# A change to a kernel

A Trainium2 kernel in Tile. Each change is traced through the code before it is run; then its result is given, and at the end why.

## The inputs

From the reference program:

~~~python
kernel_name = 'mk_adj_resnorm_d4_adj_64_a9a1d7'
~~~

The reference program's inputs, by name, type and shape:

~~~text
x: float32 [8, 2048, 64]
adj: float32 [2048, 2048]
L0_gnn_embedding: float32 [2048, 16]
L0_gnn_weight: float32 [16, 3, 64, 64]
L0_gnn_bias: float32 [16, 64]
L1_gnn_net_params: float32 [8192]
L2_gnn_weight_self: float32 [64, 64]
L2_gnn_weight_neighbor: float32 [64, 64]
L2_gnn_bias: float32 [64]
L3_gnn_weight: float32 [320, 64]
L3_gnn_bias: float32 [64]
~~~

## The kernel

This version passes the check below.

~~~python
from contextlib import ExitStack
import concourse.bass as bass
import concourse.tile as tile
from concourse import mybir
from concourse.bass import ts
from concourse.masks import make_identity
from concourse._compat import with_exitstack
F32 = mybir.dt.float32
AF = mybir.ActivationFunctionType
ALU = mybir.AluOpType
AX = mybir.AxisListType
PSUM = bass.MemoryType.PSUM
DRAM = bass.MemoryType.DRAM
P = 128
EPS = 1e-5
GW = 512
TG = GW // P
A11, A12, A22, S1, S2, S3, S4 = range(7)
DONE = (0, 3, 2, 1)
class Pump:
    def __init__(self):
        self.jobs = []
        self.later = []
        self.rate = 1
        self.gate = None
        self.owed = 0
    def add(self, gen):
        self.jobs.append(gen)
    def defer(self, gen, gap, gap2=None, need=True):
        self.later.append([gap, gap if gap2 is None else gap2, gen, need, True])
    def mark(self):
        self.gate = self.jobs[-1] if self.jobs else None
    def pass_mark(self):
        while self.gate in self.jobs:
            self.step(1)
        self.flush(False)
    def flush(self, all=True):
        for job in list(self.later):
            if all or job[3]:
                for _ in job[2]:
                    pass
                self.later.remove(job)
    def tick(self, idle=False):
        for job in list(self.later):
            job[0] -= 0.5 if idle and job[4] else 1
            if job[0] <= 0:
                job[0], job[4] = job[1], False
                if next(job[2], "done") == "done":
                    self.later.remove(job)
    def step(self, n=1):
        self.owed += n
        n, self.owed = int(self.owed), self.owed - int(self.owed)
        while n > 0 and (self.jobs or self.later):
            try:
                idle = not self.jobs
                if not idle:
                    next(self.jobs[0])
                n -= 1
                self.tick(idle)
            except StopIteration:
                self.jobs.pop(0)
    def drain(self):
        while self.jobs:
            self.step(1)
        self.flush()
@with_exitstack
def kernel_body(
    ctx: ExitStack,
    tc: tile.TileContext,
    x: bass.AP,
    xT: bass.AP,
    slices: bass.AP,
    blocks: bass.AP,
    emb: bass.AP,
    embT: bass.AP,
    w_l0: bass.AP,
    b_l0: bass.AP,
    w_l1: bass.AP,
    w_self: bass.AP,
    w_neigh: bass.AP,
    b_l2: bass.AP,
    w_l3: bass.AP,
    b_l3: bass.AP,
    out: bass.AP,
):
    nc = tc.nc
    N = x.shape[0] * x.shape[1]
    BF = x.shape[2]
    D = emb.shape[2]
    F = b_l0.shape[1]
    B = BF // F
    NT = N // P
    NG = N // GW
    NP = B // 2
    DH = D // 2
    RING = 4
    BLK = TG * GW
    big = ctx.enter_context(tc.tile_pool(name="big", bufs=1))
    const = ctx.enter_context(tc.tile_pool(name="const", bufs=1))
    small = ctx.enter_context(tc.tile_pool(name="small", bufs=1))
    ring = ctx.enter_context(tc.tile_pool(name="ring", bufs=RING))
    ring2 = None
    sums = ctx.enter_context(tc.tile_pool(name="sums", bufs=1))
    dram = ctx.enter_context(tc.tile_pool(name="dram", bufs=1, space=DRAM))
    t1T = dram.tile([NP, P, N], F32, tag="t1T", name="t1T")
    pump = Pump()
    first = ExitStack()
    xy = big.tile([P, NT, 2, BF], F32, tag="xy", name="xy")
    comb = [dram.tile([8, P, BLK], F32, tag=f"comb{q}", name=f"comb{q}") for q in range(7)]
    def slice_chunk(ns, j, parts=1):
        a = ring.tile([P, TG, NG, P], F32, tag="a", name="a")
        for c in range(parts):
            m = ts(c, TG // parts)
            nc.sync.dma_start(a[:, m], slices[ns, j][:, m])
        return a
    chunks = {}
    chunks[0, 0] = slice_chunk(0, 0, TG)
    for t in range(TG):
        nc.scalar.dma_start(xy[:, t, 0, :], x[:, t, :])
    for j in range(1, NG):
        tq = slice(j * TG, (j + 1) * TG)
        nc.sync.dma_start(xy[:, tq, 0, :], x[:, tq, :])
        chunks[0, j] = slice_chunk(0, j)
    ident = const.tile([P, P], F32, tag="ident", name="ident")
    make_identity(nc, ident)
    W1A, W1B, W2N, W2S, W3X, W3A, W3AA = range(7)
    wd = const.tile([P, 7, P], F32, tag="wd", name="wd")
    w3o = const.tile([P, 2, F], F32, tag="w3o", name="w3o")
    w2o = const.tile([P, 2, F], F32, tag="w2o", name="w2o")
    b2 = const.tile([P, F], F32, tag="b2", name="b2")
    b3 = const.tile([P, F], F32, tag="b3", name="b3")
    def xcol(slot, t, p):
        return xy[:, t, slot, ts(p, 2 * F)]
    loads = 0
    banks = 0
    p_mm2 = None
    def load(q, s):
        nonlocal loads
        loads += 1
        pool = ring2 if ring2 is not None and loads > RING and loads % (RING + 3) > RING else ring
        a = pool.tile([P, TG, TG, P], F32, tag="a", name="a")
        if q in (A11, A12, A22) and s < 4:
            i, j = {A11: (0, 0), A12: (0, 2), A22: (2, 2)}[q]
            nc.sync.dma_start(a, blocks[i + s // 2, j + s % 2])
        else:
            nc.sync.dma_start(a, comb[q][s].rearrange("p (n m c) -> p n m c", n=TG, m=TG))
        return a
    def product(src, feature, between=None, rate=1, own=None, pin=False):
        def quarter(h, c):
            return xy[:, h * NT // 2 : (h + 1) * NT // 2, src, c * 4 * F : (c + 1) * 4 * F]
        def add(out, a, b, op=ALU.add):
            nc.vector.tensor_tensor(out, a, b, op)
            return out
        def new_t():
            return sums.tile([P, NT // 2, 4 * F], F32, tag="T", name="T", bufs=3)
        def new_c():
            return sums.tile([P, 4, GW], F32, tag="C", name="C", bufs=4)
        def inner(q, b, finish, early=None):
            b11, b12, b21, b22 = (
                b[:, hm * TG : (hm + 1) * TG, ts(hc, 2 * F)] for hm in range(2) for hc in range(2)
            )
            def new():
                return sums.tile([P, TG, 2 * F], F32, tag="t", name="t", bufs=5)
            t1 = add(new(), b12, b11, ALU.subtract)
            t2 = add(new(), b22, t1, ALU.subtract)
            t3 = add(new(), b22, b12, ALU.subtract)
            t4 = add(new(), b21, t2, ALU.subtract)
            def mul(ps, s, xb, start, stop=True):
                a = load(q, s)
                for m in range(TG):
                    nc.tensor.matmul(
                        ps, xb[:, m, :], a[:, :, m, :], start=(start and m == 0),
                        stop=(m == TG - 1), skip_group_check=True,
                    )
                pump.step(pump.rate)
            def bank(n):
                nonlocal banks
                banks += 1
                pool = p_mm if p_mm2 is None or banks % 3 else p_mm2
                return pool.tile([P, GW], F32, tag="mm", name=f"mm{n}")
            pa, pb = bank("a"), bank("b")
            mul(pa, 0, b11, True)
            p1 = sums.tile([P, GW], F32, tag="p1", name="p1")
            nc.scalar.copy(p1, pa)
            if early is not None:
                early(2, p1)
            mul(pb, 5, t2, True)
            u2 = add(sums.tile([P, GW], F32, tag="u2", name="u2"), pb, p1)
            if early is not None:
                early(1, u2)
            mul(pa, 1, b21, False)
            finish(0, pa, None)
            mul(pb, 6, t3, False)
            u3 = add(sums.tile([P, GW], F32, tag="u3", name="u3"), pb, p1)
            if early is not None:
                early(3, u3)
            pc = bank("c")
            mul(pc, 4, t1, True)
            finish(3, pc, u3)
            mul(pb, 3, t4, False)
            finish(2, pb, p1)
            mul(pc, 7, b22, False)
            finish(1, pc, u2)
        def fresh(c):
            def finish(blk, ps, plus):
                if plus is None:
                    nc.scalar.copy(c[:, blk, :], ps)
                else:
                    add(c[:, blk, :], ps, plus)
            return finish,
        def onto(c, base, give=None, then=None):
            def early(blk, plus):
                add(c[:, blk, :], base[:, blk, :], plus)
            def finish(blk, ps, plus):
                add(c[:, blk, :], ps, (base if plus is None else c)[:, blk, :])
                if give is not None:
                    hand_over(c, *give, blk)
                if then is not None:
                    then(blk)
            return finish, early
        def hand_over(c, ih, ch, blk):
            pump.add(feature(2 * ih + blk // 2, 2 * ch + blk % 2, c[:, blk, :]))
        def prior(ih, ch):
            if own is not None:
                for blk in DONE:
                    pump.add(own(2 * ih + blk // 2, 2 * ch + blk % 2))
        b11, b12, b21, b22 = (quarter(h, c) for h in range(2) for c in range(2))
        pump.pass_mark()
        u, v = new_c(), new_c()
        t1 = new_t()
        sub = nc.vector.tensor_tensor(t1, b12, b11, ALU.subtract)
        if pin:
            tc.keep_in_program_order(sub)
        inner(A11, b11, *fresh(u))
        inner(S1, t1, *fresh(v))
        pump.drain()
        pump.rate = rate
        if between is not None:
            between()
        t2 = new_t()
        sub = nc.vector.tensor_tensor(t2, b22, t1, ALU.subtract)
        if pin:
            tc.keep_in_program_order(sub)
        prior(0, 0)
        c = new_c()
        inner(A12, b21, *onto(c, u, (0, 0)))
        t3 = new_t()
        sub = nc.vector.tensor_tensor(t3, b22, b12, ALU.subtract)
        if pin:
            tc.keep_in_program_order(sub)
        t4 = add(new_t(), b21, t2, ALU.subtract)
        prior(0, 1)
        prior(1, 0)
        c = new_c()
        inner(S2, t2, *onto(u, u, then=lambda blk: add(c[:, blk], u[:, blk], v[:, blk])))
        inner(S4, b22, *onto(c, c, (0, 1)))
        pump.mark()
        prior(1, 1)
        def last(blk):
            add(v[:, blk], v[:, blk], u[:, blk])
            hand_over(v, 1, 1, blk)
        inner(S3, t3, *onto(u, u, then=last))
        inner(A22, t4, *onto(u, u, (1, 0)))
    def to_nodes(dst, pool, tiles, p, hT):
        pt = pool.tile([P, TG, P], F32, tag="pt", name="pt_n")
        for k in range(TG):
            nc.tensor.transpose(pt[:, k, :], hT[:, ts(k, P)], ident)
        nc.scalar.copy(xy[:, tiles, dst, ts(p, 2 * F)], pt)
    def layernorm(i, p0, n, slot, mean=False, store=False, pool_sq=False):
        cols = slice(p0 * 2 * F, (p0 + n) * 2 * F)
        tiles = slice(i * TG, (i + 1) * TG)
        shape = [P, TG, 2 * n, F]
        v = xy[:, tiles, slot, cols].rearrange("p t (b f) -> p t b f", f=F)
        def new(tag, shape=shape[:3], bufs=1):
            return small.tile(shape, F32, tag=f"{tag}{n}", name=tag, bufs=bufs)
        if mean:
            sm = new("sm")
            nc.vector.tensor_reduce(sm, v, AX.X, ALU.add)
            nc.vector.scalar_tensor_tensor(
                v, sm.unsqueeze(3).to_broadcast(shape), -1.0 / F, v, ALU.mult, ALU.add
            )
        if n == 1:
            sq = sums.tile([P, TG, 2, F], F32, tag="t", name="sq1", bufs=5)
        else:
            sq = small.tile([P, TG, 4, F], F32, tag="sq", name="sq")
        if pool_sq:
            nc.gpsimd.tensor_tensor(sq, v, v, ALU.mult)
        else:
            nc.scalar.activation(sq, v, AF.Square)
        yield
        ss = new("ss")
        tc.keep_in_program_order(nc.vector.tensor_reduce(ss, sq, AX.X, ALU.add))
        nc.vector.tensor_scalar(ss, ss, 1.0 / F, EPS, ALU.mult, ALU.add)
        rs = new("rs")
        nc.vector.reciprocal(rs, ss)
        nc.scalar.activation(rs, rs, AF.Sqrt)
        nw = new("nw")
        nc.vector.tensor_tensor(nw, rs, rs, ALU.mult)
        nc.vector.scalar_tensor_tensor(nw, nw, -0.5, ss, ALU.mult, ALU.mult)
        nc.vector.scalar_tensor_tensor(rs, nw, 1.5, rs, ALU.add, ALU.mult)
        nc.vector.tensor_tensor(v, v, rs.unsqueeze(3).to_broadcast(shape), ALU.mult)
        if store:
            for k in range(n):
                nc.sync.dma_start(out[:, p0 + k, tiles], xy[:, tiles, slot, ts(p0 + k, 2 * F)])
        yield
    def then(feature, slot, single=(), gap=0, after=None, **kw):
        seen = set()
        def both(i, p, hT):
            yield from feature(i, p, hT)
            seen.add((i, p))
            if (i // 2, p // 2) in single:
                yield from layernorm(i, p, 1, slot, **kw)
            elif (i, p ^ 1) in seen:
                norm = layernorm(i, p - p % 2, 2, slot, **kw)
                if gap:
                    pump.defer(norm, gap, need=i < NG // 2)
                else:
                    yield from norm
                if after is not None:
                    for k in range(2):
                        pump.defer(after(i, p - p % 2 + k), 4 + k, 2, i < NG // 2)
        return both
    if True:
        l0 = first.enter_context(tc.tile_pool(name="l0", bufs=1))
        e_sb = l0.tile([P, NT, D], F32, tag="e_sb", name="e_sb")
        nc.gpsimd.dma_start(e_sb, emb)
        wn = l0.tile([P, 3, D, F], F32, tag="wn", name="wn")
        def center(w, half=slice(0, P)):
            shape = list(w.shape)
            m = small.tile([P, shape[1]], F32, tag="wm", name="wm")[half]
            nc.vector.tensor_reduce(m, w, AX.X, ALU.add)
            nc.vector.scalar_tensor_tensor(
                w, m.unsqueeze(2).to_broadcast(shape), -1.0 / F, w, ALU.mult, ALU.add
            )
        def load_weights():
            for k in range(2):
                nc.sync.dma_start(wn[k * F : (k + 1) * F], w_l0.rearrange("n i d o -> i n d o"))
            nc.gpsimd.memset(wd, 0.0)
            w3 = l0.tile([P, 5, F], F32, tag="s", name="w3", bufs=2)
            for k in range(2):
                half = slice(k * F, (k + 1) * F)
                for i, src in ((W1A, w_l1[0]), (W1B, w_l1[1]), (W2N, w_neigh), (W2S, w_self)):
                    nc.sync.dma_start(wd[half, i, half], src)
                nc.sync.dma_start(w3[half], w_l3.rearrange("(k i) o -> i k o", i=F))
            nc.sync.dma_start(b2, b_l2.to_broadcast([P, F]))
            nc.sync.dma_start(b3, b_l3.to_broadcast([P, F]))
            return w3
        def sum_weights(w3):
            nc.vector.tensor_tensor(wn[:, 0], wn[:, 0], wn[:, 2], ALU.subtract)
            nc.vector.tensor_scalar(wn[:, 2], wn[:, 2], 2.0, None, ALU.mult)
            for k in range(2):
                half = slice(k * F, (k + 1) * F)
                nc.vector.tensor_tensor(wd[half, W3A, half], w3[half, 1], w3[half, 3], ALU.add)
                nc.vector.tensor_tensor(w3[half, 2], w3[half, 2], w3[half, 4], ALU.add)
                nc.vector.tensor_tensor(wd[half, W3X, half], w3[half, 0], w3[half, 2], ALU.subtract)
                nc.vector.tensor_scalar(wd[half, W3AA, half], w3[half, 2], 2.0, None, ALU.mult)
            for k in range(2):
                half = slice(k * F, (k + 1) * F)
                center(wd[half, W2N:, half], half)
            for w in (W2S, W3X):
                nc.vector.tensor_tensor(wd[:, w, :], wd[:, w, :], ident, ALU.add)
            center(wn.rearrange("p n d o -> p (n d) o"))
            for k in range(2):
                half = slice(k * F, (k + 1) * F)
                for n, w in enumerate((W3A, W3X)):
                    nc.vector.tensor_copy(w3o[half, n], wd[half, w, half])
                for n, w in enumerate((W2N, W2S)):
                    nc.vector.tensor_copy(w2o[half, n], wd[half, w, half])
            center(b2.unsqueeze(1))
            center(b3.unsqueeze(1))
        def prepare(ns, ch):
            ch = [c.rearrange("p m i n -> p i m n") for c in ch]
            def add(out, a, b, op=ALU.add):
                nc.vector.tensor_tensor(out, a, b, op)
            def kept(tag, shape, bufs):
                s = sums.tile([P, *shape, GW], F32, tag=tag, name="s" + ("i" if tag == "C" else "o"), bufs=bufs)
                n = "ab"[: len(shape)]
                return s, s.rearrange(f"p {' '.join(n)} (m n) -> p {' '.join(n)} m n", m=TG)
            def keep(q, s0, src):
                dst = comb[q][s0 : s0 + src.shape[1]].rearrange("s p (n c) -> p s n c", n=TG)
                nc.gpsimd.dma_start(dst[:, :, ns], src)
            def inner(q, q00, q01, q10, q11):
                flat, s = kept("C", (4,), 4)
                add(s[:, 0], q10, q11)
                add(s[:, 1], s[:, 0], q00, ALU.subtract)
                add(s[:, 2], q00, q10, ALU.subtract)
                add(s[:, 3], q01, s[:, 1], ALU.subtract)
                keep(q, 4, flat)
            def raw(I, J):
                return [ch[2 * J + b][:, 2 * I + a] for a in range(2) for b in range(2)]
            def outer(a, b, op):
                flat, s = kept("T", (2, 2), 3)
                for c in range(2):
                    add(s[:, :, c], a(c), b(c), op)
                return flat
            def rq(I, J):
                return lambda c: ch[2 * J + c][:, 2 * I : 2 * I + 2]
            def sq(s):
                return lambda c: s[:, :, c].rearrange("p a (m n) -> p a m n", m=TG)
            def put(q, s):
                flat = s.rearrange("p a b c -> p (a b) c")
                keep(q, 0, flat[:, :2])
                keep(q, 3, flat[:, 3:])
                inner(q, *(flat[:, k].rearrange("p (m n) -> p m n", m=TG) for k in range(4)))
            inner(A11, *raw(0, 0))
            inner(A12, *raw(0, 1))
            inner(A22, *raw(1, 1))
            s1 = outer(rq(1, 0), rq(1, 1), ALU.add)
            put(S1, s1)
            s2 = outer(sq(s1), rq(0, 0), ALU.subtract)
            put(S2, s2)
            s4 = outer(rq(0, 1), sq(s2), ALU.subtract)
            put(S4, s4)
            s3 = outer(rq(0, 0), rq(1, 0), ALU.subtract)
            put(S3, s3)
        with tc.tile_pool(name="p_n", bufs=4, space=PSUM) as p_n, tc.tile_pool(
            name="p_tn", bufs=2, space=PSUM
        ) as p_tn, tc.tile_pool(name="p_b", bufs=1, space=PSUM) as p_b:
            rise = p_tn.tile([P, TG, P], F32, tag="pt", name="rise")
            for k in range(8):
                nc.tensor.matmul(rise[:, k % TG, :], ident, ident, start=True, stop=True)
            bias0 = sums.tile([D, F], F32, tag="p1", name="bias0")
            nc.scalar.dma_start(bias0, b_l0)
            pb = p_b.tile([P, NT, F], F32, tag="pb", name="pb")
            eT = [l0.tile([D, GW], F32, tag="xT" if g < 2 else "tT", name="eT", bufs=2) for g in range(NG)]
            for g in range(NG):
                nc.scalar.dma_start(eT[g], embT[:, ts(g, GW)])
            def biases():
                for t in range(NT):
                    tc.keep_in_program_order(nc.tensor.matmul(
                        pb[:, t, :], eT[t // TG][:, ts(t % TG, P)], bias0, start=True, stop=True
                    ))
                    if t % TG == TG - 1:
                        yield
            for ns in range(TG):
                tiles = slice(ns, NT, TG)
                ps = [p_n.tile([P, GW], F32, tag="mm", name="ps_n") for p in range(NP)]
                ch = [chunks.pop((ns, j)) for j in range(NG)]
                prepare(ns, ch)
                if ns == 1:
                    sum_weights(w3)
                for j in range(NG):
                    steps = [(p, m) for p in range(NP) for m in range(TG)]
                    if ns == 0 and j == 0:
                        steps = [(p, m) for m in range(TG) for p in range(NP)]
                    for k, (p, m) in enumerate(steps):
                        mm = nc.tensor.matmul(
                            ps[p],
                            xcol(0, TG * j + m, p),
                            ch[j][:, m],
                            start=(j == 0 and m == 0),
                            stop=(j == NG - 1 and m == TG - 1),
                            skip_group_check=True,
                        )
                        if ns == j == k == 0:
                            tc.keep_in_program_order(mm)
                        if k % TG == TG - 1:
                            pump.step()
                    if ns == TG - 1:
                        v = xy[:, j * TG : (j + 1) * TG, 0, :].rearrange("p t (b f) -> p t b f", f=F)
                        bias = pb[:, j * TG : (j + 1) * TG, :].unsqueeze(2).to_broadcast([P, TG, B, F])
                        nc.vector.tensor_tensor(v, v, bias, ALU.add)
                        sm = small.tile([P, TG, B], F32, tag="xm", name="xm")
                        nc.vector.tensor_reduce(sm, v, AX.X, ALU.add)
                        nc.vector.scalar_tensor_tensor(
                            v, sm.unsqueeze(3).to_broadcast([P, TG, B, F]), -1.0 / F, v, ALU.mult, ALU.add
                        )
                for p in range(NP):
                    hT = sums.tile([P, GW], F32, tag=f"u{2 + p % 2}", name="hT")
                    nc.scalar.copy(hT, ps[p])
                    nc.sync.dma_start(
                        t1T[p].rearrange("f (i n c) -> f i n c", i=NG, n=TG)[:, :, ns],
                        hT.rearrange("f (i c) -> f i c", i=NG),
                    )
                    def back(p=p, hT=hT, tiles=tiles):
                        to_nodes(1, p_tn, tiles, p, hT)
                        yield
                    pump.add(back())
                if ns + 1 < TG:
                    for j in range(NG):
                        chunks[ns + 1, j] = slice_chunk(ns + 1, j)
                if ns == 0:
                    w3 = load_weights()
                    pump.add(biases())
            pump.drain()
        p_mm = ctx.enter_context(tc.tile_pool(name="p_mm", bufs=2, space=PSUM))
        if True:
            p_y = first.enter_context(tc.tile_pool(name="p_y", bufs=3, space=PSUM))
            order = [
                (2 * ih + k // 2, 2 * ch + k % 2)
                for ih, ch in ((0, 0), (0, 1), (1, 1), (1, 0)) for k in DONE
            ]
            fetched = {}
            def fetch(k):
                if k < len(order):
                    i, p = order[k]
                    fetched[i, p] = [l0.tile([P, GW], F32, tag=n, name=n, bufs=2) for n in ("xT", "tT")]
                    for tile_, src in zip(fetched[i, p], (xT, t1T)):
                        nc.sync.dma_start(tile_, src[p][:, ts(i, GW)])
            def feature0(g, p, hT):
                if (g, p) == order[0]:
                    fetch(0)
                fetch(order.index((g, p)) + 1)
                terms = fetched.pop((g, p)) + [hT]
                for k in range(TG):
                    t = g * TG + k
                    acc = xy[:, t, 0, ts(p, 2 * F)].rearrange("p (b f) -> p b f", f=F)
                    s = l0.tile([P, DH, 2, F], F32, tag="s", name="s", bufs=2)
                    for h in range(2):
                        y = p_y.tile([P, 2, DH * F], F32, tag="y", name="y")
                        for n in range(3):
                            for b in range(2):
                                half = slice(b * F, (b + 1) * F)
                                nc.tensor.matmul(
                                    y[:, b, :], terms[n][half, ts(k, P)],
                                    wn[half, n, h * DH : (h + 1) * DH, :],
                                    start=(n == 0), stop=(n == 2),
                                )
                        for d in range(DH):
                            e = e_sb[:, t, h * DH + d : h * DH + d + 1]
                            if h == 0:
                                nc.vector.scalar_tensor_tensor(
                                    acc, y[:, :, ts(d, F)], e, acc, ALU.mult, ALU.add
                                )
                            else:
                                nc.scalar.activation(s[:, d], y[:, :, ts(d, F)], AF.Copy, scale=e)
                        if h == 0:
                            yield
                    n = DH // 2
                    while n:
                        nc.gpsimd.tensor_tensor(s[:, :n], s[:, :n], s[:, n : 2 * n], ALU.add)
                        n //= 2
                    nc.gpsimd.tensor_tensor(acc, acc, s[:, 0], ALU.add)
                    yield
            product(1, then(feature0, 0, gap=4, pool_sq=True), rate=4)
    late = p_z = None
    def to_late():
        nonlocal late, p_z, p_mm2, ring2, loads
        first.close()
        late = ctx.enter_context(tc.tile_pool(name="late", bufs=1))
        ring2 = ctx.enter_context(tc.tile_pool(name="ring2", bufs=3))
        loads = 0
        p_mm2 = ctx.enter_context(tc.tile_pool(name="p_mm2", bufs=1, space=PSUM))
        p_z = ctx.enter_context(tc.tile_pool(name="p_z", bufs=5, space=PSUM))
    def pair_transposed(g, p, slot):
        pt = p_z.tile([P, GW], F32, tag="z", name="pt2")
        for k in range(TG):
            nc.tensor.transpose(pt[:, ts(k, P)], xy[:, g * TG + k, slot, ts(p, 2 * F)], ident)
        xT = late.tile([P, GW], F32, tag="xT", name="xT", bufs=2)
        nc.scalar.copy(xT, pt)
        return xT
    def project(terms):
        z = p_z.tile([P, TG, P], F32, tag="z", name="z")
        for k in range(TG):
            for n, (aT, w) in enumerate(terms):
                nc.tensor.matmul(
                    z[:, k, :], aT[:, ts(k, P)], wd[:, w, :],
                    start=(n == 0), stop=(n == len(terms) - 1),
                )
        return z
    def part(g, p, slot):
        return xy[:, g * TG : (g + 1) * TG, slot, ts(p, 2 * F)]
    def feature1a(g, p, hT):
        nc.scalar.activation(part(g, p, 1), project([(hT, W1A)]), AF.Relu)
        yield
    def feature1b(g, p, hT):
        z = project([(hT, W1B)])
        nc.vector.scalar_tensor_tensor(part(g, p, 0), z, 0.0, part(g, p, 0), ALU.max, ALU.add)
        yield
    product(0, feature1a, to_late, pin=True)
    def both_terms(src, w, b):
        def own(g, p):
            xT = pair_transposed(g, p, src)
            yield
            z = [p_z.tile([P, TG, 2, F], F32, tag="z", name="z2") for _ in range(2)]
            for k in range(TG):
                for n in range(2):
                    half = slice(n * F, (n + 1) * F)
                    nc.tensor.matmul(z[n][:, k], xT[half, ts(k, P)], w[half], start=True, stop=True)
            tiles = slice(g * TG, (g + 1) * TG)
            for n in range(2):
                cols = ts(2 * p + n, F)
                nc.scalar.copy(xy[:, tiles, 0, cols], z[n][:, :, 0])
                nc.vector.tensor_tensor(
                    xy[:, tiles, 1, cols], z[n][:, :, 1],
                    b.unsqueeze(1).to_broadcast([P, TG, F]), ALU.add,
                )
            yield
        return own
    def onto_rest(g, p, hT):
        pt = p_z.tile([P, TG, P], F32, tag="z", name="pt3")
        for k in range(TG):
            nc.tensor.transpose(pt[:, k, :], hT[:, ts(k, P)], ident)
        nc.vector.tensor_tensor(part(g, p, 1), pt, part(g, p, 1), ALU.add)
        yield
    product(1, then(feature1b, 0, mean=True, after=both_terms(0, w2o, b2)), rate=2)
    product(0, then(onto_rest, 1))
    def feature3(g, p, hT):
        nc.vector.tensor_tensor(part(g, p, 0), project([(hT, W3AA)]), part(g, p, 0), ALU.add)
        yield
    product(1, feature3, own=both_terms(1, w3o, b3), rate=2)
    product(0, then(onto_rest, 1, single=[(1, 0)], store=True), rate=2)
    pump.drain()
def kernel(
    x, adj, L0_gnn_embedding, L0_gnn_weight, L0_gnn_bias, L1_gnn_net_params,
    L2_gnn_weight_self, L2_gnn_weight_neighbor, L2_gnn_bias, L3_gnn_weight, L3_gnn_bias,
):
    import numpy as np
    import concourse.bacc as bacc
    from concourse.bass_utils import run_bass_kernel_spmd
    x = np.asarray(x)
    B, N, F = x.shape
    cut = np.asarray(adj).reshape(4, 4, 128, 4, 4, 128)
    layout = [
        ("x", x.transpose(1, 0, 2).reshape(N // 128, 128, B * F).transpose(1, 0, 2)),
        ("xT", x.transpose(0, 2, 1).reshape(B // 2, 2 * F, N)),
        ("slices", cut.transpose(1, 3, 5, 4, 0, 2)),
        ("blocks", cut.transpose(0, 3, 5, 1, 4, 2)),
        ("emb", np.asarray(L0_gnn_embedding).reshape(N // 128, 128, -1).transpose(1, 0, 2)),
        ("embT", np.asarray(L0_gnn_embedding).T),
        ("w_l0", np.asarray(L0_gnn_weight).transpose(1, 2, 0, 3)),
        ("b_l0", np.asarray(L0_gnn_bias)),
        ("w_l1", np.asarray(L1_gnn_net_params).reshape(2, F, F)),
        ("w_self", np.asarray(L2_gnn_weight_self)),
        ("w_neigh", np.asarray(L2_gnn_weight_neighbor)),
        ("b_l2", np.asarray(L2_gnn_bias).reshape(1, F)),
        ("w_l3", np.asarray(L3_gnn_weight)),
        ("b_l3", np.asarray(L3_gnn_bias).reshape(1, F)),
    ]
    nc = bacc.Bacc("TRN2", target_bir_lowering=False, num_devices=1)
    arrays, args = {}, []
    for name, a in layout:
        a = np.ascontiguousarray(a)
        arrays[f"in_{name}"] = a
        args.append(
            nc.dram_tensor(f"in_{name}", a.shape, mybir.dt.from_np(a.dtype), kind="ExternalInput").ap()
        )
    args.append(nc.dram_tensor("out", (128, B // 2, N // 128, 2 * F), F32, kind="ExternalOutput").ap())
    with tile.TileContext(nc) as tc:
        kernel_body(tc, *args)
    r = run_bass_kernel_spmd(nc, [arrays], core_ids=[0])
    o = np.asarray(r.results[0]["out"])
    return np.ascontiguousarray(
        o.reshape(128, B // 2, N // 128, 2, F).transpose(1, 3, 2, 0, 4).reshape(B, N, F)
    )
~~~

## The check

Each version is built for the chip and then run in the instruction-level simulator with its race detector on. The run must end, and the outputs must be finite and agree with the reference within bounds. A version can fail by a data race, a semaphore race, a deadlock, NaN or inf, wrong values, a read of memory that it has not written, or a refusal by the build. The simulator fills memory that was never written with NaN and refuses most reads of bytes that still belong to an earlier tile. Tile gives a tile its slot at its first write; tiles of one tag take their slots in the order in which the code first writes them, while other ready work may be reordered; a deadlock over slots is found when the kernel is built. The race detector takes semaphore waits and drains, with what follows from them, as order. Queue order serves between TensorE's matmuls and transposes, except in the row-tile case below; on another engine it does not order a compute instruction's write after an earlier compute instruction's read, whatever the distance. It also counts as data races, when nothing orders them, two engines on one PSUM bank and 32-partition quadrant, reads included; two matmuls from different row tiles of one tiling mode into one bank and quadrant; and two Pool instructions in which different Q7 cores both read or both write the same 16 partitions, the cores being counted from each operand's start partition. A wait on an engine's compute instruction covers its earlier compute instructions. Most reads of SBUF or PSUM bytes last written under another tensor's name are refused, padding included.

## Change 1, to the kernel above

~~~diff
--- before.py
+++ after.py
@@ -322,8 +322,6 @@
         return both
     if True:
         l0 = first.enter_context(tc.tile_pool(name="l0", bufs=1))
-        e_sb = l0.tile([P, NT, D], F32, tag="e_sb", name="e_sb")
-        nc.gpsimd.dma_start(e_sb, emb)
         wn = l0.tile([P, 3, D, F], F32, tag="wn", name="wn")
         def center(w, half=slice(0, P)):
             shape = list(w.shape)
@@ -336,7 +334,7 @@
             for k in range(2):
                 nc.sync.dma_start(wn[k * F : (k + 1) * F], w_l0.rearrange("n i d o -> i n d o"))
             nc.gpsimd.memset(wd, 0.0)
-            w3 = l0.tile([P, 5, F], F32, tag="s", name="w3", bufs=2)
+            w3 = sums.tile([P, 5, F], F32, tag="t", name="w3", bufs=5)
             for k in range(2):
                 half = slice(k * F, (k + 1) * F)
                 for i, src in ((W1A, w_l1[0]), (W1B, w_l1[1]), (W2N, w_neigh), (W2S, w_self)):
@@ -368,7 +366,7 @@
                     nc.vector.tensor_copy(w2o[half, n], wd[half, w, half])
             center(b2.unsqueeze(1))
             center(b3.unsqueeze(1))
-        def prepare(ns, ch):
+        def prepare(ns, ch, outers):
             ch = [c.rearrange("p m i n -> p i m n") for c in ch]
             def add(out, a, b, op=ALU.add):
                 nc.vector.tensor_tensor(out, a, b, op)
@@ -402,46 +400,86 @@
                 keep(q, 0, flat[:, :2])
                 keep(q, 3, flat[:, 3:])
                 inner(q, *(flat[:, k].rearrange("p (m n) -> p m n", m=TG) for k in range(4)))
+            outers[S1] = s1 = outer(rq(1, 0), rq(1, 1), ALU.add)
+            outers[S2] = s2 = outer(sq(s1), rq(0, 0), ALU.subtract)
             inner(A11, *raw(0, 0))
+            outers[S3] = s3 = outer(rq(0, 0), rq(1, 0), ALU.subtract)
+            yield
+            put(S1, s1)
+            yield
+            put(S2, s2)
+            outers[S4] = s4 = outer(rq(0, 1), sq(s2), ALU.subtract)
             inner(A12, *raw(0, 1))
             inner(A22, *raw(1, 1))
-            s1 = outer(rq(1, 0), rq(1, 1), ALU.add)
-            put(S1, s1)
-            s2 = outer(sq(s1), rq(0, 0), ALU.subtract)
-            put(S2, s2)
-            s4 = outer(rq(0, 1), sq(s2), ALU.subtract)
+            yield
+            put(S3, s3)
             put(S4, s4)
-            s3 = outer(rq(0, 0), rq(1, 0), ALU.subtract)
-            put(S3, s3)
+            yield
         with tc.tile_pool(name="p_n", bufs=4, space=PSUM) as p_n, tc.tile_pool(
             name="p_tn", bufs=2, space=PSUM
-        ) as p_tn, tc.tile_pool(name="p_b", bufs=1, space=PSUM) as p_b:
+        ) as p_tn, tc.tile_pool(name="p_b", bufs=1, space=PSUM) as p_b, tc.tile_pool(
+            name="xs", bufs=1
+        ) as xs:
             rise = p_tn.tile([P, TG, P], F32, tag="pt", name="rise")
             for k in range(8):
                 nc.tensor.matmul(rise[:, k % TG, :], ident, ident, start=True, stop=True)
-            bias0 = sums.tile([D, F], F32, tag="p1", name="bias0")
-            nc.scalar.dma_start(bias0, b_l0)
+            bias0 = small.tile([P, F], F32, tag="bias0", name="bias0")
+            for k in range(2):
+                nc.scalar.dma_start(bias0[k * F : k * F + D], b_l0)
             pb = p_b.tile([P, NT, F], F32, tag="pb", name="pb")
-            eT = [l0.tile([D, GW], F32, tag="xT" if g < 2 else "tT", name="eT", bufs=2) for g in range(NG)]
+            e_tile = small.tile([P, TG, 4, F], F32, tag="sq", name="eT").rearrange("p t b f -> p (t b f)")
+            eT = [e_tile[g % 2 * F : g % 2 * F + D, ts(g // 2, GW)] for g in range(NG)]
             for g in range(NG):
                 nc.scalar.dma_start(eT[g], embT[:, ts(g, GW)])
             def biases():
                 for t in range(NT):
+                    g = t // TG
                     tc.keep_in_program_order(nc.tensor.matmul(
-                        pb[:, t, :], eT[t // TG][:, ts(t % TG, P)], bias0, start=True, stop=True
+                        pb[:, t, :], eT[g][:, ts(t % TG, P)], bias0[g % 2 * F : g % 2 * F + D],
+                        start=True, stop=True,
                     ))
                     if t % TG == TG - 1:
                         yield
-            for ns in range(TG):
-                tiles = slice(ns, NT, TG)
-                ps = [p_n.tile([P, GW], F32, tag="mm", name="ps_n") for p in range(NP)]
-                ch = [chunks.pop((ns, j)) for j in range(NG)]
-                prepare(ns, ch)
-                if ns == 1:
-                    sum_weights(w3)
+            def xq(h, c):
+                v = xy[:, h * NT // 2 : (h + 1) * NT // 2, 0, c * 4 * F : (c + 1) * 4 * F]
+                return v.rearrange("p (t h) c -> p t h c", h=2)
+            T = [
+                xy[:, 2:NT:TG, 1, :].rearrange("p t (h c) -> p t h c", h=2),
+                xs.tile([P, NT // 4, 2, 4 * F], F32, tag="T2", name="T2"),
+                xy[:, 3:NT:TG, 1, :].rearrange("p t (h c) -> p t h c", h=2),
+                xs.tile([P, NT // 4, 2, 4 * F], F32, tag="T4", name="T4"),
+            ]
+            def sums_of_x():
+                sub = ALU.subtract
+                nc.vector.tensor_tensor(T[0], xq(0, 1), xq(0, 0), sub)
+                nc.vector.tensor_tensor(T[1], xq(1, 1), T[0], sub)
+                nc.vector.tensor_tensor(T[2], xq(1, 1), xq(0, 1), sub)
+                nc.vector.tensor_tensor(T[3], xq(1, 0), T[1], sub)
+            def join_bias(h, c):
+                v = xq(h, c).rearrange("p t h (b f) -> p (t h) b f", f=F)
+                bias = pb[:, h * NT // 2 : (h + 1) * NT // 2, :].unsqueeze(2)
+                nc.vector.tensor_tensor(v, v, bias.to_broadcast([P, NT // 2, B // 2, F]), ALU.add)
+            def load_chunks(ns, *js):
+                if ns < TG:
+                    for j in js:
+                        chunks[ns, j] = slice_chunk(ns, j)
+            def bank():
+                return p_n.tile([P, GW], F32, tag="mm", name="ps_n")
+            def keep_t1(ns, p, hT):
+                nc.sync.dma_start(
+                    t1T[p].rearrange("f (i n c) -> f i n c", i=NG, n=TG)[:, :, ns],
+                    hT.rearrange("f (i c) -> f i c", i=NG),
+                )
+            def new_h():
+                return sums.tile([P, GW], F32, tag="t", name="hT", bufs=5)
+            def back(ns, p, hT):
+                to_nodes(1, p_tn, slice(ns, NT, TG), p, hT)
+                yield
+            def plain_slice(ns, ch):
+                ps = [bank() for p in range(NP)]
                 for j in range(NG):
                     steps = [(p, m) for p in range(NP) for m in range(TG)]
-                    if ns == 0 and j == 0:
+                    if j == 0:
                         steps = [(p, m) for m in range(TG) for p in range(NP)]
                     for k, (p, m) in enumerate(steps):
                         mm = nc.tensor.matmul(
@@ -452,40 +490,118 @@
                             stop=(j == NG - 1 and m == TG - 1),
                             skip_group_check=True,
                         )
-                        if ns == j == k == 0:
+                        if j == k == 0:
                             tc.keep_in_program_order(mm)
-                        if k % TG == TG - 1:
-                            pump.step()
-                    if ns == TG - 1:
-                        v = xy[:, j * TG : (j + 1) * TG, 0, :].rearrange("p t (b f) -> p t b f", f=F)
-                        bias = pb[:, j * TG : (j + 1) * TG, :].unsqueeze(2).to_broadcast([P, TG, B, F])
-                        nc.vector.tensor_tensor(v, v, bias, ALU.add)
-                        sm = small.tile([P, TG, B], F32, tag="xm", name="xm")
-                        nc.vector.tensor_reduce(sm, v, AX.X, ALU.add)
-                        nc.vector.scalar_tensor_tensor(
-                            v, sm.unsqueeze(3).to_broadcast([P, TG, B, F]), -1.0 / F, v, ALU.mult, ALU.add
+                hT = [new_h() for p in range(NP)]
+                for p in range(NP):
+                    nc.scalar.copy(hT[p], ps[p])
+                return hT
+            def fast_slice(ns, ch, held):
+                outers = {}
+                parts = prepare(ns, ch, outers)
+                def raw(I, J):
+                    return lambda j, m: ch[2 * J + j][:, m, 2 * I : 2 * I + 2]
+                def summed(q):
+                    return lambda j, m: outers[q][:, :, j, ts(m, P)]
+                def x_of(h, c):
+                    return lambda k, p: xcol(0, h * NT // 2 + k, 2 * c + p)
+                def t_of(n):
+                    return lambda k, p: T[n - 1][:, k // 2, k % 2, ts(p, 2 * F)]
+                def mul(ps, a, b, start=True):
+                    for p in range(2):
+                        for k in range(NT // 2):
+                            nc.tensor.matmul(
+                                ps[:, ts(p, GW // 2)], b(k, p), a(k // TG, k % TG),
+                                start=(start and p == k == 0), stop=(k == NT // 2 - 1),
+                                skip_group_check=True,
+                            )
+                        pump.step()
+                    return ps
+                hT = {}
+                def done(blk, ps, plus):
+                    ih, c = blk // 2, blk % 2
+                    for p in range(2):
+                        if 2 * c + p not in hT:
+                            hT[2 * c + p] = new_h()
+                        nc.vector.tensor_tensor(
+                            hT[2 * c + p][:, ts(ih, GW // 2)], ps[:, ts(p, GW // 2)],
+                            plus[:, ts(p, GW // 2)], ALU.add,
                         )
-                for p in range(NP):
-                    hT = sums.tile([P, GW], F32, tag=f"u{2 + p % 2}", name="hT")
-                    nc.scalar.copy(hT, ps[p])
-                    nc.sync.dma_start(
-                        t1T[p].rearrange("f (i n c) -> f i n c", i=NG, n=TG)[:, :, ns],
-                        hT.rearrange("f (i c) -> f i c", i=NG),
-                    )
-                    def back(p=p, hT=hT, tiles=tiles):
-                        to_nodes(1, p_tn, tiles, p, hT)
-                        yield
-                    pump.add(back())
-                if ns + 1 < TG:
-                    for j in range(NG):
-                        chunks[ns + 1, j] = slice_chunk(ns + 1, j)
+                def plus(tag, a, b):
+                    u = sums.tile([P, GW], F32, tag=tag, name=tag)
+                    nc.vector.tensor_tensor(u, a, b, ALU.add)
+                    return u
+                next(parts)
+                pa = mul(bank(), raw(0, 0), x_of(0, 0))
+                p1 = sums.tile([P, GW], F32, tag="p1", name="p1")
+                nc.scalar.copy(p1, pa)
+                load_chunks(ns + 1, 0, 1)
+                next(parts)
+                p2 = mul(bank(), raw(0, 1), x_of(1, 0))
+                if ns == TG - 1:
+                    join_bias(0, 1)
+                    join_bias(0, 0)
+                pc = mul(bank(), summed(S1), t_of(1))
+                for job in held:
+                    pump.add(back(*job))
+                next(parts)
+                pb_ = mul(bank(), summed(S2), t_of(2))
+                u2 = plus("u2", pb_, p1)
+                done(0, p2, p1)
+                pd = mul(bank(), raw(1, 1), t_of(4))
+                load_chunks(ns + 1, 2, 3)
+                nc.vector.tensor_tensor(u2, pc, u2, ALU.add)
+                next(parts)
+                if ns == TG - 1:
+                    join_bias(1, 0)
+                mul(pb_, summed(S3), t_of(3), start=False)
+                u3 = plus("u3", pb_, p1)
+                done(3, pc, u3)
+                done(2, pd, u3)
+                pe = mul(bank(), summed(S4), x_of(1, 1))
+                done(1, pe, u2)
+                return [hT[p] for p in range(NP)]
+            for ns in range(TG):
+                ch = [chunks.pop((ns, j)) for j in range(NG)]
                 if ns == 0:
+                    for n, _ in enumerate(prepare(ns, ch, {})):
+                        if n == 1:
+                            sums_of_x()
+                    hT = plain_slice(ns, ch)
+                    load_chunks(1, *range(NG))
                     w3 = load_weights()
                     pump.add(biases())
+                else:
+                    if ns == 1:
+                        sum_weights(w3)
+                    hT = fast_slice(ns, ch, held)
+                for p in range(NP):
+                    keep_t1(ns, p, hT[p])
+                held = []
+                for p in range(NP):
+                    if ns == TG - 2:
+                        held.append((ns, p, hT[p]))
+                    else:
+                        pump.add(back(ns, p, hT[p]))
+            join_bias(1, 1)
             pump.drain()
+        def centered(h, c):
+            v = xy[:, h * NT // 2 : (h + 1) * NT // 2, 0, c * 4 * F : (c + 1) * 4 * F]
+            v = v.rearrange("p t (b f) -> p t b f", f=F)
+            sm = small.tile([P, NT // 2, B // 2], F32, tag="xm", name="xm")
+            nc.vector.tensor_reduce(sm, v, AX.X, ALU.add)
+            yield
+            sm = sm.unsqueeze(3).to_broadcast([P, NT // 2, B // 2, F])
+            nc.vector.scalar_tensor_tensor(v, sm, -1.0 / F, v, ALU.mult, ALU.add)
+            yield
+        for h, c in ((0, 0), (0, 1), (1, 1), (1, 0)):
+            pump.add(centered(h, c))
         p_mm = ctx.enter_context(tc.tile_pool(name="p_mm", bufs=2, space=PSUM))
         if True:
             p_y = first.enter_context(tc.tile_pool(name="p_y", bufs=3, space=PSUM))
+            l0y = first.enter_context(tc.tile_pool(name="l0y", bufs=1))
+            e_sb = l0y.tile([P, NT, D], F32, tag="e_sb", name="e_sb")
+            nc.gpsimd.dma_start(e_sb, emb)
             order = [
                 (2 * ih + k // 2, 2 * ch + k % 2)
                 for ih, ch in ((0, 0), (0, 1), (1, 1), (1, 0)) for k in DONE
@@ -494,7 +610,7 @@
             def fetch(k):
                 if k < len(order):
                     i, p = order[k]
-                    fetched[i, p] = [l0.tile([P, GW], F32, tag=n, name=n, bufs=2) for n in ("xT", "tT")]
+                    fetched[i, p] = [l0y.tile([P, GW], F32, tag=n, name=n, bufs=2) for n in ("xT", "tT")]
                     for tile_, src in zip(fetched[i, p], (xT, t1T)):
                         nc.sync.dma_start(tile_, src[p][:, ts(i, GW)])
             def feature0(g, p, hT):
@@ -505,7 +621,7 @@
                 for k in range(TG):
                     t = g * TG + k
                     acc = xy[:, t, 0, ts(p, 2 * F)].rearrange("p (b f) -> p b f", f=F)
-                    s = l0.tile([P, DH, 2, F], F32, tag="s", name="s", bufs=2)
+                    s = l0y.tile([P, DH, 2, F], F32, tag="s", name="s", bufs=2)
                     for h in range(2):
                         y = p_y.tile([P, 2, DH * F], F32, tag="y", name="y")
                         for n in range(3):
~~~

### Trace

1. The hunks, in order.
- `e_sb` leaves `l0`; it reappears in `l0y` after the PSUM block.
- `w3` moves to `sums`, tag "t", bufs=5.
- `prepare` becomes a generator with four yields; order of "T" (bufs=3) and "C" (bufs=4) tiles changes.
- New pool `xs` (T2, T4); `bias0` becomes [P, F], loaded at partitions 0 and F; `eT` becomes four views of one "sq" tile; `biases` slices both operands by `g % 2 * F`; bank `pb` unchanged.
- `T[0]`, `T[2]` alias slot 1 of `xy`; new `sums_of_x`, `join_bias`, `plain_slice`, `fast_slice`; "mm" banks of `p_n` (bufs=4); `hT` moves to tag "t".
- `centered` replaces the in-loop centring; `xT`, `tT`, `s` move to `l0y`.

2. Constants. The host reshape gives N = 2048, so NT = 16, NG = 4, TG = 4, GW = 512. `ts(p, 2 * F)` feeds a 128-wide transpose, so F = 64. `quarter` splits BF into two runs of 4F, so BF = 512, B = 8, NP = 4. `y` is [P, 2, DH * F] with one bank of 512 fp32 per `b`, so DH = 8, D = 16. `pb` is 16 × 64 × 4 = 4096 bytes: bank A holds t = 0..7, bank B t = 8..15. PSUM: 4 + 2 + 2 = 8 banks, as before.

3. `eT` and `bias0`. `e_tile` flattens to [128, 1024]. g = 0: partitions 0..15, columns 0..511; g = 1: partitions 64..79, columns 0..511; g = 2: 0..15, 512..1023; g = 3: 64..79, 512..1023. Each is written by `nc.scalar.dma_start(eT[g], ...)`. `bias0` is written at 0..15 and 64..79, exactly the ranges `bias0[g % 2 * F : g % 2 * F + D]` reads. Both operands of a matmul start on the same partition, 0 or 64, a legal tile row. Every read has a writer.

4. Do the bias matmuls come from different row tiles into one bank? By hand:
- t = 0..3: g = 0, operands at partition 0, K = 16, output `pb[:, t, :]` bytes 0..1023, bank A, all 128 partitions.
- t = 4..7: g = 1, operands at partition 64, bytes 1024..2047, bank A.
- t = 8..11: g = 2, partition 0, bank B. t = 12..15: g = 3, partition 64, bank B.
The Trainium skill, TensorE: Matmul & The Clock Gate, states that the row of the tile position follows the operands' start partition. So t = 3 is row tile 0 and t = 4 is row tile 64, same K and M, same tiling mode, same bank, all four quadrants. The Trainium skill, PSUM — Partial Sum Buffer, states that different row tiles may not access one bank at once and that software must synchronise them. In the old code every `eT[g]` and `bias0` started at partition 0. In `feature0` and `both_terms` the two halves go to separate banks (`y[:, b, :]`, `z[n]`); here they share one.

5. What orders t = 3 against t = 4? `tc.keep_in_program_order` gives queue order, which the check does not accept across row tiles. Both are TensorE matmuls into one tile, and between two such instructions Tile gives queue order only. Between them stands a `yield`. The generator is added at the end of ns = 0, ahead of the four `back` jobs. In `fast_slice(1)`, `pa = mul(...)` steps twice: group g = 0 after p = 0, group g = 1 after p = 1; `p2 = mul(...)` yields g = 2 and g = 3. Between g = 0 and g = 1 TensorE runs the eight p = 1 matmuls of `pa`, reading `xy` and `ch`, whose producers are DMAs that never wait on a bias matmul. Order would need an explicit drain of TensorE between them, or TensorE to wait, at or before t = 4, on a TensorE instruction at or after t = 3, directly or through another engine that had waited on one. `nc.scalar.copy(p1, pa)` waits on `pa`, but t = 4 depends only on the DMAs of `eT[1]` and `bias0`. No printed line supplies the wait. Between g = 2 and g = 3 lie the p = 1 matmuls of `p2`, in the same position. The race on bank A stands, and again on bank B.

6. Tag "t" slots. First writes: `hT` ×4 of ns = 0 (slots 1 to 4), `w3` (5). At ns = 1 the `done` order allocates hT0, hT1 (blk 0), hT2, hT3 (blk 3). hT0 needs a slot freed by `back(0, 0)` plus `keep_t1`, or by `sum_weights`. Steps: four for biases, then `pc` and `pb_` step four times, covering `back(0, 0..3)` before `done(0, ...)`. At ns = 3 the held four of ns = 2 are added after `pc`; `pb_` steps twice (backs 0, 1), `done(0)` takes the free slot and one freed; `pd` steps backs 2, 3 before `done(3)`. No cycle.

7. "mm" banks, four slots: `pa`, `p2`, `pc`, `pb_`; `pd` takes `pa`'s slot after the `p1` copy, `pe` takes `p2`'s after `done(0, p2, p1)`. Both releases are written earlier. `start=(start and p == k == 0)` clears the bank's bits once; p = 1 columns find clear bits and overwrite; `start=False` on S3 accumulates after `u2` has read `pb_`. This follows the disjoint-column idiom.

8. Aliased `T`. `T[0]` occupies slot 1 of tiles 2, 6, 10, 14, written by `back(2, p)`; these are held until after `pc`, the last reader of `t_of(1)` at ns = 3. `T[2]` occupies tiles 3, 7, 11, 15, written by `back(3, p)`, added after `fast_slice(3)`. `back(0)`, `back(1)` touch other tiles. Shapes [P, 4, 2, 256] match `xq`. The overwrites come after the reads.

9. `join_bias` against x reads at ns = 3: (0, 0) after `pa`, (1, 0) after `p2`, (1, 1) after `pe`; (0, 1) is read only by `sums_of_x` at ns = 0. One PSUM input each, legal on VectorE.

10. Algebra. `done(0)`: P2 + P1. `u2` = P6 + P1, then + `pc`; `done(1)` adds S4·B22. `u3` = P6 + P7 + P1; `done(3)` adds `pc`; `done(2)` adds A22·T4 with T4 = B21 − T2. These are the Winograd sums.

11. Ring and "T". `load_chunks(ns + 1, 0, 1)` waits for `ch[0]`, `ch[1]` releases; their readers `pa`, s2, s3, inner A11 are all earlier. Chunks 2, 3 free after `pd`. s4 takes s1's slot after `put(S1)` and `pc`, written before the third `next(parts)`. At ns = 0 no matmul reads the outers.

12. `centered` jobs: `pass_mark` with gate None runs none; they step during A11 and finish at `pump.drain()`, before `feature0`. SBUF: `xs` adds 16 KiB while `l0` sheds `e_sb`, `xT`, `tT`, `s`, about 13 KiB, and `bias0` adds 256 bytes; how the allocator reuses `xs` for `l0y` is not printed.

13. Weighing. Steps 6 to 12 close; space is a small open risk at build. The fault of steps 4 and 5 is present on every schedule: two row tiles write one bank of `pb` with queue order only, early in ns = 1. The forecast is a data race, a PSUM bank conflict.

Verdict before the run: it fails with a data race (chance of passing: 12 in 100).

### Result

The version failed with a data race.

~~~text
PsumBankConflict: PSUM bank conflict (core 0): PE WRITE(pb_137) and the earlier PE WRITE(pb_137) both use PSUM bank 6, partitions 0-31, and nothing orders them: the earlier instruction is PE instruction #84 and engine PE is only synchronized with PE instructions through #60. PSUM collision: two Tensor Engine matmuls from different row tiles (stationary operands at SBUF partitions 0 and 64, tiling mode 32x128) write the same PSUM bank quadrant (partitions 0-127 and 0-127) without ordering. The PE array runs different row tiles of one tiling mode concurrently; on trn2 this is NRT error 1004 (PSUM_COLLISION) at 4 or more fp32 columns per matmul and silently wrong sums at 1-2 columns.
Prior Instruction I-377 :  PE Matmult out=[dt.float32@pb_137_set+192:[[1024, 128], [1, 64]]] in=[dt.float32@bias0_134_set:[[64, 16], [1, 64]], dt.float32@eT_138_set+384:[[1024, 16], [1, 128]]] start_tensor_calc=True stop_tensor_calc=True tile_size=(32, 128) tile_position=(0, 0) 
Current Instruction I-386 :  PE Matmult wait:S[DMAHW4_49]>=32 out=[dt.float32@pb_137_set+256:[[1024, 128], [1, 64]]] in=[dt.float32@bias0_134_set+4096:[[64, 16], [1, 64]], dt.float32@eT_138_set+65536:[[1024, 16], [1, 128]]] start_tensor_calc=True stop_tensor_calc=True tile_size=(32, 128) tile_position=(64, 0) 
~~~

## Why change 1 failed

Another version passed the same check. Against the failing version:

~~~diff
--- before.py
+++ after.py
@@ -428,14 +428,14 @@
                 nc.scalar.dma_start(bias0[k * F : k * F + D], b_l0)
             pb = p_b.tile([P, NT, F], F32, tag="pb", name="pb")
             e_tile = small.tile([P, TG, 4, F], F32, tag="sq", name="eT").rearrange("p t b f -> p (t b f)")
-            eT = [e_tile[g % 2 * F : g % 2 * F + D, ts(g // 2, GW)] for g in range(NG)]
+            eT = [e_tile[g // 2 * F : g // 2 * F + D, ts(g % 2, GW)] for g in range(NG)]
             for g in range(NG):
                 nc.scalar.dma_start(eT[g], embT[:, ts(g, GW)])
             def biases():
                 for t in range(NT):
                     g = t // TG
                     tc.keep_in_program_order(nc.tensor.matmul(
-                        pb[:, t, :], eT[g][:, ts(t % TG, P)], bias0[g % 2 * F : g % 2 * F + D],
+                        pb[:, t, :], eT[g][:, ts(t % TG, P)], bias0[g // 2 * F : g // 2 * F + D],
                         start=True, stop=True,
                     ))
                     if t % TG == TG - 1:
~~~

`eT[g]` and `bias0[g % 2 * F : g % 2 * F + D]` put odd `g` at partition 64. `pb` holds 16 × 64 = 1024 fp32 per partition, two banks, so t = 0..7 share one. I-377 writes `pb` at +192 = 3 × 64 (t = 3, tile_position (0, 0)). I-386 writes at +256 (t = 4, tile_position (64, 0), `eT` +65536 = 64 × 1024) and shows only a DMA wait.

The deciding rule comes from the message and from the Trainium skill, PSUM — Partial Sum Buffer: different row tiles of one tiling mode must not write one bank and quadrant unsynchronised. `tc.keep_in_program_order` gives queue order only. In the original kernel the same matmul was safe because all operands started at partition 0.

The repair's `g // 2 * F` in both operands puts t = 0..7 on row 0 and t = 8..15 on row 64, one row tile per bank. That is a cure, and it also removes the t = 11/12 pair, which the failing run did not report.

Harm on a chip is unsettled. At 64 columns an overlap raises error 1004. But the code issues eight matmuls of `pa` between the pair, and the Trainium skill, TensorE: Matmul & The Clock Gate, says matmuls complete in program order, an order the message does not count across row tiles.

The trace in hindsight. Steps 4 and 5 decided it and named the reported pair, t = 3 against t = 4.

False steps, none touching the outcome:
- Step 9, "(0, 1) is read only by `sums_of_x`": `plain_slice` also reads it through `xcol` at ns = 0.
- Step 11 leaves s1 out of the readers of `ch[0]` and `ch[1]`: `outer(rq(1, 0), rq(1, 1), ALU.add)` reads both, also earlier, so the list is incomplete.
- Step 12, "about 13 KiB": `e_sb` 1 + `xT` 4 + `tT` 4 + `s` 8 = 17 KiB.
- Step 12, "finish at `pump.drain()`": the jobs need 8 steps, A11 gives 7, so the last instruction is issued in S1.

The version built and ran, which settles the space doubt of step 12, left open on unprinted allocator behaviour. The repaired version's pass supports steps 6 to 11 in the simulator.

To carry over. When a change packs small-K matmul operands onto different start partitions, list for each matmul its row tile and its output PSUM bank. Two row tiles of one tiling mode writing one bank and quadrant need a wait or an explicit drain between them, or separate banks or quadrants; queue order does not satisfy the check.
